# Per-pair split between gathered and matmul-selected fields, start-up id loads, and layer-2 waits in a DLRM tower kernel

A Trainium2 kernel in raw Bass, reviewed for correctness before it was run.

## The reference

~~~python
import numpy as np
import jax
import jax.numpy as jnp
def _softmax(x, axis=-1):
    return jax.nn.softmax(x, axis=axis)
def _gelu(x):
    return jax.nn.gelu(x, approximate=True)
def _silu(x):
    return jax.nn.silu(x)
def _sigmoid(x):
    return jax.nn.sigmoid(x)
def _layernorm(x, axis=-1, eps=1e-05):
    m = jnp.mean(x, axis=axis, keepdims=True)
    v = jnp.var(x, axis=axis, keepdims=True)
    return (x - m) / jnp.sqrt(v + eps)
def _scatter_add(tgt, idx, src, axis=0):
    return tgt.at[idx].add(src)
def _segment_sum(src, seg, n):
    return jax.ops.segment_sum(src, seg, n)
kernel_name = 'mk_dlrm_tower_d1_rec_r8_8c47dd'
def setup_inputs(seed: int=0):
    np.random.seed(seed)
    _w = jnp.asarray
    def _rec_inputs():
        import jax
        import jax.numpy as jnp
        _tk = jax.random.key(seed)
        dense_ctx = jax.random.normal(jax.random.fold_in(_tk, 190), (2048, 16), jnp.float32)
        ids = jnp.stack([jax.random.randint(jax.random.fold_in(_tk, 200 + f), (2048,), 0, v, jnp.int32) for f, v in enumerate([1000, 1000, 1250, 1250, 1000, 1000, 1000, 1000, 1000, 12500, 12500, 1250, 1250, 1250, 1250, 1000, 12500, 1250, 12500, 1000, 1000, 1250, 1000, 1250, 1000, 12500, 12500, 1000, 1250, 12500, 12500, 1000])], axis=1)
        tbl_0 = 0.05 * jax.random.normal(jax.random.fold_in(_tk, 500 + 0), (1000, 256), jnp.float32)
        tbl_1 = 0.05 * jax.random.normal(jax.random.fold_in(_tk, 500 + 1), (1000, 256), jnp.float32)
        tbl_2 = 0.05 * jax.random.normal(jax.random.fold_in(_tk, 500 + 2), (1250, 256), jnp.float32)
        tbl_3 = 0.05 * jax.random.normal(jax.random.fold_in(_tk, 500 + 3), (1250, 256), jnp.float32)
        tbl_4 = 0.05 * jax.random.normal(jax.random.fold_in(_tk, 500 + 4), (1000, 256), jnp.float32)
        tbl_5 = 0.05 * jax.random.normal(jax.random.fold_in(_tk, 500 + 5), (1000, 256), jnp.float32)
        tbl_6 = 0.05 * jax.random.normal(jax.random.fold_in(_tk, 500 + 6), (1000, 256), jnp.float32)
        tbl_7 = 0.05 * jax.random.normal(jax.random.fold_in(_tk, 500 + 7), (1000, 256), jnp.float32)
        tbl_8 = 0.05 * jax.random.normal(jax.random.fold_in(_tk, 500 + 8), (1000, 256), jnp.float32)
        tbl_9 = 0.05 * jax.random.normal(jax.random.fold_in(_tk, 500 + 9), (12500, 256), jnp.float32)
        tbl_10 = 0.05 * jax.random.normal(jax.random.fold_in(_tk, 500 + 10), (12500, 256), jnp.float32)
        tbl_11 = 0.05 * jax.random.normal(jax.random.fold_in(_tk, 500 + 11), (1250, 256), jnp.float32)
        tbl_12 = 0.05 * jax.random.normal(jax.random.fold_in(_tk, 500 + 12), (1250, 256), jnp.float32)
        tbl_13 = 0.05 * jax.random.normal(jax.random.fold_in(_tk, 500 + 13), (1250, 256), jnp.float32)
        tbl_14 = 0.05 * jax.random.normal(jax.random.fold_in(_tk, 500 + 14), (1250, 256), jnp.float32)
        tbl_15 = 0.05 * jax.random.normal(jax.random.fold_in(_tk, 500 + 15), (1000, 256), jnp.float32)
        tbl_16 = 0.05 * jax.random.normal(jax.random.fold_in(_tk, 500 + 16), (12500, 256), jnp.float32)
        tbl_17 = 0.05 * jax.random.normal(jax.random.fold_in(_tk, 500 + 17), (1250, 256), jnp.float32)
        tbl_18 = 0.05 * jax.random.normal(jax.random.fold_in(_tk, 500 + 18), (12500, 256), jnp.float32)
        tbl_19 = 0.05 * jax.random.normal(jax.random.fold_in(_tk, 500 + 19), (1000, 256), jnp.float32)
        tbl_20 = 0.05 * jax.random.normal(jax.random.fold_in(_tk, 500 + 20), (1000, 256), jnp.float32)
        tbl_21 = 0.05 * jax.random.normal(jax.random.fold_in(_tk, 500 + 21), (1250, 256), jnp.float32)
        tbl_22 = 0.05 * jax.random.normal(jax.random.fold_in(_tk, 500 + 22), (1000, 256), jnp.float32)
        tbl_23 = 0.05 * jax.random.normal(jax.random.fold_in(_tk, 500 + 23), (1250, 256), jnp.float32)
        tbl_24 = 0.05 * jax.random.normal(jax.random.fold_in(_tk, 500 + 24), (1000, 256), jnp.float32)
        tbl_25 = 0.05 * jax.random.normal(jax.random.fold_in(_tk, 500 + 25), (12500, 256), jnp.float32)
        tbl_26 = 0.05 * jax.random.normal(jax.random.fold_in(_tk, 500 + 26), (12500, 256), jnp.float32)
        tbl_27 = 0.05 * jax.random.normal(jax.random.fold_in(_tk, 500 + 27), (1000, 256), jnp.float32)
        tbl_28 = 0.05 * jax.random.normal(jax.random.fold_in(_tk, 500 + 28), (1250, 256), jnp.float32)
        tbl_29 = 0.05 * jax.random.normal(jax.random.fold_in(_tk, 500 + 29), (12500, 256), jnp.float32)
        tbl_30 = 0.05 * jax.random.normal(jax.random.fold_in(_tk, 500 + 30), (12500, 256), jnp.float32)
        tbl_31 = 0.05 * jax.random.normal(jax.random.fold_in(_tk, 500 + 31), (1000, 256), jnp.float32)
        _rk = jax.random.fold_in(_tk, 7)
        W_top1 = 0.0441942 * jax.random.normal(jax.random.fold_in(_tk, 801), (512, 512), jnp.float32)
        W_top2 = 0.0441942 * jax.random.normal(jax.random.fold_in(_tk, 802), (512, 256), jnp.float32)
        W_top3 = 0.0625 * jax.random.normal(jax.random.fold_in(_tk, 803), (256, 1), jnp.float32)
        b_top1 = jnp.zeros((512,), jnp.float32)
        b_top2 = jnp.zeros((256,), jnp.float32)
        return (dense_ctx, ids, tbl_0, tbl_1, tbl_2, tbl_3, tbl_4, tbl_5, tbl_6, tbl_7, tbl_8, tbl_9, tbl_10, tbl_11, tbl_12, tbl_13, tbl_14, tbl_15, tbl_16, tbl_17, tbl_18, tbl_19, tbl_20, tbl_21, tbl_22, tbl_23, tbl_24, tbl_25, tbl_26, tbl_27, tbl_28, tbl_29, tbl_30, tbl_31, W_top1, b_top1, W_top2, b_top2, W_top3)
    dense_ctx, ids, tbl_0, tbl_1, tbl_2, tbl_3, tbl_4, tbl_5, tbl_6, tbl_7, tbl_8, tbl_9, tbl_10, tbl_11, tbl_12, tbl_13, tbl_14, tbl_15, tbl_16, tbl_17, tbl_18, tbl_19, tbl_20, tbl_21, tbl_22, tbl_23, tbl_24, tbl_25, tbl_26, tbl_27, tbl_28, tbl_29, tbl_30, tbl_31, W_top1, b_top1, W_top2, b_top2, W_top3 = _rec_inputs()
    def _L0_rec_setup():
        import jax, jax.numpy as jnp
        import numpy as np
        B, N, D = (1024, 32, 256)
        key = jax.random.key(seed)
        x = jax.random.normal(key, (B, N, D), dtype=jnp.float32)
        return {'x': x}
    _L0_rec_all = _L0_rec_setup()
    _L0_rec_in = {k: v for k, v in _L0_rec_all.items() if k in ()}
    del _L0_rec_all
    return {'dense_ctx': dense_ctx, 'ids': ids, 'tbl_0': tbl_0, 'tbl_1': tbl_1, 'tbl_2': tbl_2, 'tbl_3': tbl_3, 'tbl_4': tbl_4, 'tbl_5': tbl_5, 'tbl_6': tbl_6, 'tbl_7': tbl_7, 'tbl_8': tbl_8, 'tbl_9': tbl_9, 'tbl_10': tbl_10, 'tbl_11': tbl_11, 'tbl_12': tbl_12, 'tbl_13': tbl_13, 'tbl_14': tbl_14, 'tbl_15': tbl_15, 'tbl_16': tbl_16, 'tbl_17': tbl_17, 'tbl_18': tbl_18, 'tbl_19': tbl_19, 'tbl_20': tbl_20, 'tbl_21': tbl_21, 'tbl_22': tbl_22, 'tbl_23': tbl_23, 'tbl_24': tbl_24, 'tbl_25': tbl_25, 'tbl_26': tbl_26, 'tbl_27': tbl_27, 'tbl_28': tbl_28, 'tbl_29': tbl_29, 'tbl_30': tbl_30, 'tbl_31': tbl_31, 'W_top1': W_top1, 'b_top1': b_top1, 'W_top2': W_top2, 'b_top2': b_top2, 'W_top3': W_top3}
def reference(dense_ctx, ids, tbl_0, tbl_1, tbl_2, tbl_3, tbl_4, tbl_5, tbl_6, tbl_7, tbl_8, tbl_9, tbl_10, tbl_11, tbl_12, tbl_13, tbl_14, tbl_15, tbl_16, tbl_17, tbl_18, tbl_19, tbl_20, tbl_21, tbl_22, tbl_23, tbl_24, tbl_25, tbl_26, tbl_27, tbl_28, tbl_29, tbl_30, tbl_31, W_top1, b_top1, W_top2, b_top2, W_top3):
    import jax
    import jax.numpy as jnp
    def _L0_rec_ref(x):
        import jax, jax.numpy as jnp
        import numpy as np
        B, N, D = (1024, 32, 256)
        b, n, d = x.shape
        iu, ju = jnp.triu_indices(n, k=1)
        dots = jnp.einsum('bnd,bmd->bnm', x, x)
        return dots[:, iu, ju]
    e = jnp.stack([tbl_0[ids[:, 0]], tbl_1[ids[:, 1]], tbl_2[ids[:, 2]], tbl_3[ids[:, 3]], tbl_4[ids[:, 4]], tbl_5[ids[:, 5]], tbl_6[ids[:, 6]], tbl_7[ids[:, 7]], tbl_8[ids[:, 8]], tbl_9[ids[:, 9]], tbl_10[ids[:, 10]], tbl_11[ids[:, 11]], tbl_12[ids[:, 12]], tbl_13[ids[:, 13]], tbl_14[ids[:, 14]], tbl_15[ids[:, 15]], tbl_16[ids[:, 16]], tbl_17[ids[:, 17]], tbl_18[ids[:, 18]], tbl_19[ids[:, 19]], tbl_20[ids[:, 20]], tbl_21[ids[:, 21]], tbl_22[ids[:, 22]], tbl_23[ids[:, 23]], tbl_24[ids[:, 24]], tbl_25[ids[:, 25]], tbl_26[ids[:, 26]], tbl_27[ids[:, 27]], tbl_28[ids[:, 28]], tbl_29[ids[:, 29]], tbl_30[ids[:, 30]], tbl_31[ids[:, 31]]], axis=1)
    z = _L0_rec_ref(e)
    z = z.reshape(z.shape[0], -1)
    h = jnp.concatenate([z, dense_ctx], axis=1)
    h = jnp.maximum(h @ W_top1 + b_top1, 0.0)
    h = jnp.maximum(h @ W_top2 + b_top2, 0.0)
    y = h @ W_top3
    return y
_drawn_inputs = setup_inputs
def setup_inputs(seed=0):
    import zlib
    import numpy as np
    out = dict(_drawn_inputs(seed))
    spreads = {'b_top1': (0.0, 0.1), 'b_top2': (0.0, 0.1)}
    factors = {}
    for name, (base, spread) in spreads.items():
        noise = np.random.default_rng([zlib.crc32(name.encode()), seed]).standard_normal(out[name].shape)
        drawn = base * np.exp(spread * noise) if base else spread * noise
        out[name] = jnp.asarray(drawn.astype(out[name].dtype))
    for name, factor in factors.items():
        out[name] = (out[name] * factor).astype(out[name].dtype)
    return out
~~~

## The kernel before

This version passed the check below.

~~~python
import concourse.bass as bass
from concourse import mybir
from contextlib import ExitStack
P = 128
D_HALVES = 2
QUAD = 4
PAIR = 2
DMA = 16
SELECTED = (19, 20, 22, 24, 27, 31)
SELECT_CHUNKS = 8
RING = 13
SPRAY = 16
TILED = 2
EARLY = 2
ROWS_AT_ONCE = 2
GATHERED = (2, 0, 0, 0, 0, 0, 0, 0)
SELECT_AFTER = (1, 2, 4, 5)
def field_order(fields):
    return [f for f in range(fields) if f not in SELECTED] + list(SELECTED)
def squares(fields):
    first, side = 0, fields // 2
    while side:
        yield first, side
        first += fields // 2 * side
        side //= 2
def rows_of_w1(fields, features):
    order, rows = field_order(fields), []
    for _, side in squares(fields):
        for b in range(fields // 2 // side):
            for a in range(2 * b * side, (2 * b + 1) * side):
                for c in range((2 * b + 1) * side, (2 * b + 2) * side):
                    i, j = sorted((order[a], order[c]))
                    rows.append(i * (fields - 1) - i * (i - 1) // 2 + j - i - 1)
    return rows + list(range(len(rows), features))
def build(nc, dense_ctx, ids, ids_by_field, table_row_numbers, tables, w1, b1, w2, b2, w3, y):
    f32, i32, u32, f32r = mybir.dt.float32, mybir.dt.int32, mybir.dt.uint32, mybir.dt.float32r
    ALU, ACT = mybir.AluOpType, mybir.ActivationFunctionType
    batch, fields = ids.shape
    width = tables[0].shape[1]
    ctx_width = dense_ctx.shape[1]
    h1, h2 = w1.shape[1], w2.shape[1]
    pairs_of_fields = fields * (fields - 1) // 2
    features = pairs_of_fields + ctx_width
    tiles = batch // P
    groups = P // QUAD
    firsts = fields - 1
    bank_groups = 8
    fills = groups // bank_groups
    fills_each = fills // 2
    k1, m1, m2 = features // P, h1 // P, h2 // P
    assert width == D_HALVES * P and features == k1 * P and fields == groups == P // QUAD
    assert k1 == 4 and m1 == 4 and m2 == 2 and tiles % PAIR == 0 and fills == 4
    order = field_order(fields)
    n_sel = len(SELECTED)
    n_rows = fields - n_sel
    pair_cols = PAIR * P
    select_rows = tables[SELECTED[0]].shape[0] // SELECT_CHUNKS
    part = SELECT_CHUNKS // 2
    sprayed_rows = select_rows // SPRAY * SPRAY
    assert all(tables[f].shape[0] == SELECT_CHUNKS * select_rows for f in SELECTED) and select_rows <= P
    quads = -(-n_rows // QUAD)
    def n_gathered(t):
        return n_rows + GATHERED[t // PAIR]
    rows_before = [sum(n_gathered(i) for i in range(t)) for t in range(tiles)]
    assert len(GATHERED) == tiles // PAIR and max(GATHERED) == GATHERED[0] <= quads * QUAD - n_rows
    def places(t, k):
        return range(k * QUAD, min((k + 1) * QUAD, n_gathered(t)))
    quad_sems = RING // QUAD + 1
    every_quad = [(t, k) for t in range(tiles) for k in range(quads)]
    def slots(g):
        t, k = every_quad[g]
        return [(rows_before[t] + place) % RING for place in places(t, k)]
    quad_of_row = [g for g, (t, k) in enumerate(every_quad) for _ in places(t, k)]
    def rows_landed(g):
        return sum(len(places(*every_quad[i])) for i in range(g % quad_sems, g + 1, quad_sems))
    def jobs(t):
        p = (t + 1) // PAIR
        if p >= tiles // PAIR:
            return []
        own = [(p, i) for i in range(GATHERED[p], n_sel)]
        return own if t == 0 else own[:EARLY] if t % PAIR else own[EARLY:]
    jobs_before = [sum(n_sel - GATHERED[q] for q in range(p)) for p in range(tiles // PAIR + 1)]
    def job_number(p, i):
        return jobs_before[p] + i - GATHERED[p]
    def ids_loads(p, i):
        j = job_number(p, i)
        return len([n for n in range(jobs_before[1], j + 1) if n % 2 == j % 2])
    def jobs_in_bank(bank, p):
        return len(range(bank, jobs_before[p + 1], 2))
    def table_place(i):
        return (i - GATHERED[0]) % n_sel
    def quad_turned(t, at):
        g = t * quads + at + (t % PAIR if t > 1 else 0)
        return g if g < len(every_quad) else None
    last_tile = tiles - 1
    def fills_copied(t):
        return t * fills_each + (fills - fills_each if t == tiles else 0)
    with ExitStack() as ctx:
        def sbuf(name, shape, dt=f32):
            return ctx.enter_context(nc.sbuf_tensor(name, shape, dt))
        def psum(name, shape):
            return ctx.enter_context(nc.psum_tensor(name, shape, f32))
        def sem(name):
            return ctx.enter_context(nc.semaphore(name))
        ids_sb = sbuf("ids_sb", [P, tiles, fields], i32)
        rows = sbuf("rows", [P, RING, width])
        emb_t = [sbuf(f"emb_t{u}", [P, D_HALVES, P, fields]) for u in range(PAIR)]
        dots_sb = sbuf("dots", [P, firsts * groups])
        dots_t_sb = sbuf("dots_t", [P, (fields + 1) * fields])
        hid2_sb = sbuf("hid2_t", [P, m2 * P])
        free_rows = rows[:].rearrange("p r w -> p (r w)")
        spread_at, hid2_at = 4 * width, 9 * width
        assert RING >= 10 and (fields + 1) * fields <= hid2_at - spread_at and firsts * groups <= spread_at
        def dots_of(t):
            return free_rows[:, 0:firsts * groups] if t == last_tile else dots_sb[:]
        def dots_t_of(t):
            return free_rows[:, spread_at:spread_at + (fields + 1) * fields] if t == last_tile else dots_t_sb[:]
        def hid2_of(t):
            words = free_rows[:, hid2_at:hid2_at + m2 * P] if t == last_tile else hid2_sb[:]
            return words.rearrange("p (k s) -> p k s", s=P)
        def packed_of(t):
            return dots_of(t)[:, 0:features]
        def feat_of(t):
            return dots_t_of(t)[:, 0:k1 * P].rearrange("p (k s) -> p k s", s=P)
        def hid1_of(t):
            return dots_t_of(t)[:, k1 * P:(k1 + m1) * P].rearrange("p (k s) -> p k s", s=P)
        def y_of(t):
            return hid2_of(t)[0:1, 0, :]
        ctx_sb = sbuf("ctx_sb", [P, tiles, ctx_width])
        w1_sb = sbuf("w1_sb", [P, k1, h1])
        w2_sb = sbuf("w2_sb", [P, m1, h2])
        w3_sb = sbuf("w3_sb", [P, m2])
        b1_sb = sbuf("b1_sb", [P, m1])
        b2_sb = sbuf("b2_sb", [P, m2])
        ident = sbuf("ident", [P, P])
        sel_high = sbuf("sel_high", [select_rows, n_sel, SELECT_CHUNKS, width], f32r)
        sel_at = -(-nc.sbuf_base // 32) * 32
        sel_low = sbuf("sel_low", [select_rows, n_sel, SELECT_CHUNKS, width], f32r)
        sel_raw = nc.alloc_sbuf_tensor_at("sel_raw", [select_rows, n_sel, SELECT_CHUNKS * width], f32, offset=sel_at)
        sel_ids = [sbuf(f"sel_ids{s}", [P, pair_cols], i32) for s in range(2)]
        first_ids = dots_t_sb[:, 0:4 * pair_cols].rearrange("p (j s) -> p j s", s=pair_cols).bitcast(i32)
        def ids_of(p, i):
            return first_ids[:, i - GATHERED[0], :] if p == 0 else sel_ids[job_number(p, i) % 2][:]
        onehot = sbuf("onehot", [select_rows, SELECT_CHUNKS, pair_cols], f32r)
        row_numbers = sbuf("row_numbers", [select_rows, SELECT_CHUNKS])
        tr_ps = [[psum(f"tr_ps{h}{b}", [P, QUAD, P]) for b in range(2)] for h in range(D_HALVES)]
        gram_ps = [psum(f"gram_ps{k}", [P, QUAD * P]) for k in range(2)]
        sel_ps = [psum(f"sel_ps{b}", [P, D_HALVES, pair_cols]) for b in range(2)]
        def gram_out(t, fill):
            bank = gram_ps[fill % 2][:]
            if t == last_tile:
                bank = (sel_ps[fill][:] if fill < 2 else tr_ps[0][fill - 2][:]).rearrange("p a s -> p (a s)")
            return bank[:, 0:bank_groups * TILED * firsts].rearrange("p (g n) -> p g n", g=bank_groups)
        def mlp_ps(t, k):
            return tr_ps[1][k][:].rearrange("p a s -> p (a s)") if t == last_tile else gram_ps[k][:]
        ids_loaded = [sem(f"ids_loaded{i}") for i in range(2)]
        rows_loaded = [sem(f"rows_loaded{r}") for r in range(quad_sems)]
        tables_loaded = [sem(f"tables_loaded{n}") for n in range(n_sel)]
        numbers_loaded = sem("numbers_loaded")
        tables_high = sem("tables_high")
        tables_split = sem("tables_split")
        first_ids_loaded = sem("first_ids_loaded")
        sel_ids_loaded = [sem(f"sel_ids_loaded{s}") for s in range(2)]
        onehot_built = [sem(f"onehot_built{s}") for s in range(2)]
        half_selected = [sem(f"half_selected{s}") for s in range(2)]
        sel_copied = [[sem(f"sel_copied{b}{u}") for u in range(PAIR)] for b in range(2)]
        weights_loaded = sem("weights_loaded")
        ctx_loaded = sem("ctx_loaded")
        ident_filled = sem("ident_filled")
        ident_ready = sem("ident_ready")
        transposed = [sem(f"transposed{h}") for h in range(D_HALVES)]
        emb_copied = [sem(f"emb_copied{h}") for h in range(D_HALVES)]
        gram_done = [sem(f"gram_done{k}") for k in range(2)]
        dots_copied = [sem(f"dots_copied{k}") for k in range(2)]
        dots_spread = sem("dots_spread")
        packed_ready = [sem(f"packed_ready{k}") for k in range(2)]
        turned = [sem(f"turned{k}") for k in range(2)]
        feat_copied = [sem(f"feat_copied{k}") for k in range(2)]
        layer1_done = [sem(f"layer1_done{k}") for k in range(2)]
        hid1_copied = [sem(f"hid1_copied{k}") for k in range(2)]
        layer2_done = [sem(f"layer2_done{k}") for k in range(2)]
        hid2_copied = [sem(f"hid2_copied{k}") for k in range(2)]
        layer3_done = sem("layer3_done")
        y_copied = sem("y_copied")
        y_stored = sem("y_stored")
        def wait(eng, s, value):
            if value > 0:
                eng.wait_ge(s, value)
        block = ctx.enter_context(nc.Block())
        @block.sync
        def _(sp):
            def load_sel_ids(p, i):
                f = SELECTED[i]
                ids_of_pair = ids_by_field[f:f + 1, p * pair_cols:(p + 1) * pair_cols].to_broadcast([P, pair_cols])
                if p == 0:
                    sp.dma_start(ids_of(p, i), ids_of_pair).then_inc(first_ids_loaded, DMA)
                else:
                    j = job_number(p, i)
                    wait(sp, onehot_built[1], j - 1)
                    sp.dma_start(ids_of(p, i), ids_of_pair).then_inc(sel_ids_loaded[j % 2], DMA)
            def load_table(n):
                table = tables[SELECTED[n]].rearrange("(c p r) w -> p c (r w)", p=select_rows, r=ROWS_AT_ONCE)
                raw = sel_raw[:, n, :].rearrange("p (c x) -> p c x", x=ROWS_AT_ONCE * width)
                sp.dma_start(raw[0:sprayed_rows], table[0:sprayed_rows]).then_inc(tables_loaded[n], DMA)
                sp.dma_start(raw[sprayed_rows:select_rows], table[sprayed_rows:select_rows]
                             ).then_inc(tables_loaded[n], DMA)
            sp.dma_start(ids_sb[:, 0, :], ids[0:P, :]).then_inc(ids_loaded[0], DMA)
            sp.dma_start(ids_sb[:, 1:tiles, :], ids[P:batch, :].rearrange("(t p) f -> p t f", p=P)
                         ).then_inc(ids_loaded[1], DMA)
            sp.dma_start(row_numbers[:], table_row_numbers).then_inc(numbers_loaded, DMA)
            for job in jobs(0):
                load_sel_ids(*job)
            for n in sorted(range(n_sel), key=table_place):
                load_table(n)
            sp.dma_start(w1_sb[:], w1.rearrange("(k p) n -> p k n", p=P)).then_inc(weights_loaded, DMA)
            sp.dma_start(w2_sb[:], w2.rearrange("(k p) n -> p k n", p=P)).then_inc(weights_loaded, DMA)
            sp.dma_start(ctx_sb[:], dense_ctx.rearrange("(t p) n -> p t n", p=P)).then_inc(ctx_loaded, DMA)
            with nc.allow_non_contiguous_dma(reason="columns of a few hundred words, once"):
                sp.dma_start(w3_sb[:], w3.rearrange("(k p) o -> p (k o)", p=P)).then_inc(weights_loaded, DMA)
                sp.dma_start(b1_sb[:], b1.rearrange("(k p) -> p k", p=P)).then_inc(weights_loaded, DMA)
                sp.dma_start(b2_sb[:], b2.rearrange("(k p) -> p k", p=P)).then_inc(weights_loaded, DMA)
            for job in jobs(1):
                load_sel_ids(*job)
            for t in range(1, tiles + 1):
                sooner = 2 if t % PAIR else 1
                for job in jobs(t + 1)[:sooner]:
                    load_sel_ids(*job)
                sp.wait_ge(y_copied, t)
                sp.dma_start(y[(t - 1) * P:t * P, :].rearrange("s o -> o s"), y_of(t - 1)).then_inc(y_stored, DMA)
                for job in jobs(t + 1)[sooner:]:
                    load_sel_ids(*job)
            sp.wait_ge(y_stored, DMA * tiles)
        @block.gpsimd
        def _(pool):
            nc.gpsimd.memset(ident[:], 1.0).then_inc(ident_filled, 1)
            pool.wait_ge(ident_filled, 1)
            nc.gpsimd.affine_select(out=ident[:], in_=ident[:], compare_op=ALU.is_equal, fill=0.0, base=0,
                                    pattern=[[-1, P]], channel_multiplier=1).then_inc(ident_ready, 1)
            freed = 0
            for g, (t, k) in enumerate(every_quad):
                if k == 0 and t < 2:
                    pool.wait_ge(ids_loaded[t], DMA)
                for slot, place in zip(slots(g), places(t, k)):
                    j = rows_before[t] + place - RING
                    if j >= 0 and quad_of_row[j] >= freed:
                        freed = quad_of_row[j] + 1
                        pool.wait_ge(transposed[1], freed)
                    f = order[place]
                    pool.indirect_dma_start(
                        out=rows[:, slot, :], out_offset=None, in_=tables[f],
                        in_offset=bass.IndirectOffsetOnAxis(ap=ids_sb[:, t, f:f + 1].bitcast(u32), axis=0),
                    ).then_inc(rows_loaded[g % quad_sems], DMA)
        @block.tensor
        def _(pe):
            def transpose(g, h):
                if g is None:
                    return
                if h == 0:
                    pe.wait_ge(rows_loaded[g % quad_sems], rows_landed(g) * DMA)
                wait(pe, emb_copied[h], g - 1)
                for j, slot in enumerate(slots(g)):
                    last = nc.tensor.transpose(tr_ps[h][g % 2][:, j, :], rows[:, slot, h * P:(h + 1) * P], ident[:])
                last.then_inc(transposed[h], 1)
            def gram(t, fill):
                u, k, turn_of_bank = t % PAIR, fill % 2, fill // 2
                if fill == 0:
                    for h in range(D_HALVES):
                        pe.wait_ge(emb_copied[h], (t + 1) * quads)
                    for b in range(2):
                        pe.wait_ge(sel_copied[b][u], jobs_in_bank(b, t // PAIR))
                out = gram_out(t, fill)
                if t == last_tile:
                    pass
                elif turn_of_bank:
                    pe.wait_ge(dots_copied[k], t * fills_each + turn_of_bank)
                elif k == 0:
                    wait(pe, y_copied, t)
                else:
                    wait(pe, hid2_copied[1], t)
                for g in range(bank_groups):
                    s = (fill * bank_groups + g) * QUAD
                    for h in range(D_HALVES):
                        for c in range(0, QUAD, TILED):
                            own = emb_t[u][:, h, s + c:s + c + TILED, :]
                            last = nc.tensor.matmul(out[c * fields:(c + TILED) * fields, g, :],
                                                    own.rearrange("p s f -> p (s f)"), own[:, :, 0:firsts],
                                                    start=(h == 0), stop=(h == D_HALVES - 1))
                last.then_inc(gram_done[k], 1)
            def turn(t):
                for k in range(2):
                    pe.wait_ge(dots_copied[k], fills_copied(t + 1))
                    pe.wait_ge(packed_ready[k], t + 1)
                for i in range(k1):
                    k, j = i * 2 // k1, i % (k1 // 2)
                    last = nc.tensor.transpose(mlp_ps(t, k)[:, j * P:(j + 1) * P], packed_of(t)[:, i * P:(i + 1) * P],
                                               ident[:])
                    if j == k1 // 2 - 1:
                        last.then_inc(turned[k], 1)
            def layer1(t):
                for k in range(2):
                    pe.wait_ge(feat_copied[k], t + 1)
                for m in range(m1):
                    k, at = m * 2 // m1, (m % (m1 // 2)) * P
                    for i in range(k1):
                        last = nc.tensor.matmul(mlp_ps(t, k)[:, at:at + P], w1_sb[:, i, m * P:(m + 1) * P],
                                                feat_of(t)[:, i, :], start=(i == 0), stop=(i == k1 - 1))
                    if m % (m1 // 2) == m1 // 2 - 1:
                        last.then_inc(layer1_done[k], 1)
            def layer2(t):
                for k in range(2):
                    pe.wait_ge(hid1_copied[k], t + 1)
                for m in range(m2):
                    for i in range(m1):
                        last = nc.tensor.matmul(mlp_ps(t, m)[:, 0:P], w2_sb[:, i, m * P:(m + 1) * P],
                                                hid1_of(t)[:, i, :], start=(i == 0), stop=(i == m1 - 1))
                    last.then_inc(layer2_done[m], 1)
            def layer3(t):
                for k in range(2):
                    pe.wait_ge(hid2_copied[k], t + 1)
                for i in range(m2):
                    last = nc.tensor.matmul(mlp_ps(t, 0)[0:1, 0:P], w3_sb[:, i:i + 1], hid2_of(t)[:, i, :],
                                            start=(i == 0), stop=(i == m2 - 1))
                last.then_inc(layer3_done, 1)
            def select(job, h):
                if job is None:
                    return
                p, i = job
                j = job_number(p, i)
                if h == 0:
                    if i < GATHERED[0] or p == 0:
                        pe.wait_ge(tables_split, table_place(i) + 1)
                    for u in range(PAIR):
                        wait(pe, sel_copied[j % 2][u], j // 2)
                for half in range(2):
                    if h == 0:
                        pe.wait_ge(onehot_built[half], j + 1)
                    for c in range(half * part, (half + 1) * part):
                        for table in (sel_high, sel_low):
                            last = nc.tensor.matmul(sel_ps[j % 2][:, h, :], table[:, i, c, h * P:(h + 1) * P],
                                                    onehot[:, c, :], start=(c == 0 and table is sel_high),
                                                    stop=(c == SELECT_CHUNKS - 1 and table is sel_low))
                    if h == 1:
                        last.then_inc(half_selected[half], 1)
            def odd_period(t):
                early = (jobs(t) + [None] * EARLY)[:EARLY]
                def turning(at):
                    for h in range(D_HALVES):
                        transpose(quad_turned(t, at), h)
                gram(t - 1, 0)
                select(early[0], 0)
                turning(0)
                gram(t - 1, 1)
                select(early[0], 1)
                turning(1)
                gram(t - 1, 2)
                gram(t - 1, 3)
                turning(2)
                for h in range(D_HALVES):
                    select(early[1], h)
                turn(t - 1)
                turning(3)
                if t == 1:
                    pe.wait_ge(weights_loaded, 5 * DMA)
                layer1(t - 1)
                turning(4)
                layer2(t - 1)
                transpose(quad_turned(t, 5), 0)
                layer3(t - 1)
                transpose(quad_turned(t, 5), 1)
                if t == 1:
                    turning(6)
            def even_period(t):
                late = (jobs(t) + [None] * 4)[:4]
                def turning(at):
                    for h in range(D_HALVES):
                        transpose(quad_turned(t, at), h)
                gram(t - 1, 0)
                gram(t - 1, 1)
                turning(0)
                gram(t - 1, 2)
                gram(t - 1, 3)
                turning(1)
                for h in range(D_HALVES):
                    select(late[0], h)
                turn(t - 1)
                turning(2)
                layer1(t - 1)
                turning(3)
                layer2(t - 1)
                select(late[1], 0)
                layer3(t - 1)
                select(late[1], 1)
                turning(4)
                for h in range(D_HALVES):
                    select(late[2], h)
                turning(5)
                select(late[3], 0)
                turning(6)
                select(late[3], 1)
                turning(7)
            def last_periods():
                t = last_tile
                def turning(at):
                    for h in range(D_HALVES):
                        transpose(quad_turned(t, at), h)
                gram(t - 1, 0)
                turning(0)
                gram(t - 1, 1)
                turning(1)
                gram(t - 1, 2)
                gram(t - 1, 3)
                turning(2)
                turn(t - 1)
                turning(3)
                layer1(t - 1)
                turning(4)
                turning(5)
                for fill in range(fills):
                    gram(t, fill)
                layer2(t - 1)
                turn(t)
                layer1(t)
                layer3(t - 1)
                layer2(t)
                layer3(t)
            pe.wait_ge(ident_ready, 1)
            first_jobs = jobs(0)
            for g in range(quads):
                for h in range(D_HALVES):
                    transpose(g, h)
                if g in SELECT_AFTER:
                    for h in range(D_HALVES):
                        select(first_jobs[SELECT_AFTER.index(g)], h)
            for t in range(1, last_tile, PAIR):
                odd_period(t)
                even_period(t + 1)
            last_periods()
        def emb_copy(eng, h, copy, g):
            if g is None:
                return
            (t, k) = every_quad[g]
            at = places(t, k)
            eng.wait_ge(transposed[h], g + 1)
            copy(emb_t[t % PAIR][:, h, :, at[0]:at[-1] + 1].rearrange("p (g s) f -> p f s g", s=QUAD),
                 tr_ps[h][g % 2][:, 0:len(at), :].rearrange("p f (s g) -> p f s g", s=QUAD)
                 ).then_inc(emb_copied[h], 1)
        def sel_copy(copy, job, u):
            p, i = job
            j = job_number(p, i)
            copy(emb_t[u][:, :, :, n_rows + i].rearrange("p h (g s) -> p h s g", s=QUAD),
                 sel_ps[j % 2][:, :, u * P:(u + 1) * P].rearrange("p h (s g) -> p h s g", s=QUAD)
                 ).then_inc(sel_copied[j % 2][u], 1)
        def dots_block(copy, t, fill, s):
            dots = dots_of(t).rearrange("p (f g) -> p f g", g=groups)
            own, at = slice(s * fields, (s + 1) * fields), s % TILED * firsts
            return copy(dots[own, :, fill * bank_groups:(fill + 1) * bank_groups].rearrange("p f g -> p g f"),
                        gram_out(t, fill)[own, :, at:at + firsts])
        def dots_copy(eng, k, copy, t, turn_of_bank):
            fill = 2 * turn_of_bank + k
            eng.wait_ge(gram_done[k], t * fills_each + turn_of_bank + 1)
            for s in range(QUAD):
                last = dots_block(copy, t, fill, s)
            last.then_inc(dots_copied[k], 1)
        def last_dots_copy(eng, who, copy, fill):
            eng.wait_ge(gram_done[fill % 2], last_tile * fills_each + fill // 2 + 1)
            for s in range(who * QUAD // 2, (who + 1) * QUAD // 2):
                last = dots_block(copy, last_tile, fill, s)
            last.then_inc(dots_copied[who], 1)
        def pack_copy(who, copy, t):
            packed = packed_of(t)
            if who == 0:
                copy(packed[:, pairs_of_fields:], ctx_sb[:, t, :])
            for first, side in squares(fields):
                if (side == fields // 2) == (who == 1):
                    count = fields // 2 // side
                    seen = dots_t_of(t).rearrange("p (b x) -> p b x", b=count)[:, :, 0:side * fields]
                    seen = seen.rearrange("p b (i j) -> p b i j", j=fields)[:, :, :, side:2 * side]
                    to = packed[:, first:first + count * side * side]
                    last = copy(to.rearrange("p (b i j) -> p b i j", b=count, j=side), seen)
            last.then_inc(packed_ready[who], 1)
        def turn_copy(eng, k, copy, t):
            eng.wait_ge(turned[k], t + 1)
            half = slice(k * k1 // 2, (k + 1) * k1 // 2)
            copy(feat_of(t)[:, half, :], mlp_ps(t, k)[:, 0:k1 // 2 * P].rearrange("p (k s) -> p k s", s=P)
                 ).then_inc(feat_copied[k], 1)
        def layer1_copy(eng, k, bias_relu, t):
            eng.wait_ge(layer1_done[k], t + 1)
            for j in range(m1 // 2):
                m = k * m1 // 2 + j
                last = bias_relu(hid1_of(t)[:, m, :], mlp_ps(t, k)[:, j * P:(j + 1) * P], b1_sb[:, m:m + 1])
            last.then_inc(hid1_copied[k], 1)
        def layer2_copy(eng, k, bias_relu, t):
            eng.wait_ge(layer2_done[k], t + 1)
            if k == 0 and t != last_tile:
                wait(eng, y_stored, t * DMA)
            bias_relu(hid2_of(t)[:, k, :], mlp_ps(t, k)[:, 0:P], b2_sb[:, k:k + 1]).then_inc(hid2_copied[k], 1)
        @block.vector
        def _(dve):
            copy = nc.vector.tensor_copy
            def bias_relu(out, x, bias):
                return nc.vector.tensor_scalar(out, x, bias, 0.0, ALU.add, ALU.max)
            def split_table(at):
                n = (at + GATHERED[0]) % n_sel
                dve.wait_ge(tables_high, at + 1)
                nc.vector.tensor_tensor(sel_low[:, n].rearrange("p c w -> p (c w)"), sel_raw[:, n, :],
                                        sel_high[:, n].rearrange("p c w -> p (c w)").bitcast(f32), ALU.subtract
                                        ).then_inc(tables_split, 1)
            def build_onehot(job, half):
                if job is None:
                    return
                j = job_number(*job)
                if half == 0:
                    if job[0] == 0:
                        dve.wait_ge(numbers_loaded, DMA)
                        dve.wait_ge(first_ids_loaded, len(jobs(0)) * DMA)
                    else:
                        dve.wait_ge(sel_ids_loaded[j % 2], ids_loads(*job) * DMA)
                wait(dve, half_selected[half], j)
                for c in range(part):
                    at = half * part + c
                    last = nc.vector.tensor_scalar(onehot[:, at, :], ids_of(*job)[0:select_rows, :],
                                                   row_numbers[:, at:at + 1], None, ALU.is_equal)
                last.then_inc(onehot_built[half], 1)
            def spread(t):
                for k in range(2):
                    dve.wait_ge(dots_copied[k], fills_copied(t + 1))
                nc.vector.transpose(dots_t_of(t)[:, 0:firsts * fields], dots_of(t)).then_inc(dots_spread, 1)
            def y_copy(t):
                dve.wait_ge(layer3_done, t + 1)
                copy(y_of(t), mlp_ps(t, 0)[0:1, 0:P]).then_inc(y_copied, 1)
            def turn_dots(t):
                spread(t)
                dve.wait_ge(dots_spread, t + 1)
                pack_copy(0, copy, t)
            def odd_period(t):
                early = (jobs(t) + [None] * EARLY)[:EARLY]
                next_late = (jobs(t + 1) + [None])[0]
                def emb(at):
                    emb_copy(dve, 0, copy, quad_turned(t, at))
                dots_copy(dve, 0, copy, t - 1, 0)
                emb(0)
                build_onehot(early[1], 0)
                build_onehot(early[1], 1)
                emb(1)
                dots_copy(dve, 0, copy, t - 1, 1)
                emb(2)
                turn_dots(t - 1)
                turn_copy(dve, 0, copy, t - 1)
                emb(3)
                layer1_copy(dve, 0, bias_relu, t - 1)
                build_onehot(next_late, 0)
                emb(4)
                layer2_copy(dve, 0, bias_relu, t - 1)
                build_onehot(next_late, 1)
                emb(5)
                y_copy(t - 1)
                if t == 1:
                    emb(6)
            def even_period(t):
                late = (jobs(t) + [None] * 4)[:4]
                next_early = (jobs(t + 1) + [None])[0]
                def emb(at):
                    emb_copy(dve, 0, copy, quad_turned(t, at))
                after = [late[i + 1] if late[i + 1:] and late[i + 1] else next_early if late[i] else None
                         for i in range(4)]
                dots_copy(dve, 0, copy, t - 1, 0)
                emb(0)
                dots_copy(dve, 0, copy, t - 1, 1)
                for job in jobs(t - 1):
                    dve.wait_ge(gram_done[1], t * fills_each)
                    sel_copy(copy, job, 1)
                emb(1)
                turn_dots(t - 1)
                turn_copy(dve, 0, copy, t - 1)
                emb(2)
                build_onehot(after[0], 0)
                layer1_copy(dve, 0, bias_relu, t - 1)
                build_onehot(after[0], 1)
                emb(3)
                layer2_copy(dve, 0, bias_relu, t - 1)
                y_copy(t - 1)
                build_onehot(after[1], 0)
                build_onehot(after[1], 1)
                emb(4)
                build_onehot(after[2], 0)
                build_onehot(after[2], 1)
                emb(5)
                emb(6)
                build_onehot(after[3], 0)
                build_onehot(after[3], 1)
                emb(7)
            def last_periods():
                t = last_tile
                def emb(at):
                    emb_copy(dve, 0, copy, quad_turned(t, at))
                dots_copy(dve, 0, copy, t - 1, 0)
                emb(0)
                emb(1)
                dots_copy(dve, 0, copy, t - 1, 1)
                emb(2)
                turn_dots(t - 1)
                turn_copy(dve, 0, copy, t - 1)
                emb(3)
                layer1_copy(dve, 0, bias_relu, t - 1)
                emb(4)
                emb(5)
                for fill in range(fills):
                    last_dots_copy(dve, 0, copy, fill)
                turn_dots(t)
                turn_copy(dve, 0, copy, t)
                layer2_copy(dve, 0, bias_relu, t - 1)
                layer1_copy(dve, 0, bias_relu, t)
                y_copy(t - 1)
                layer2_copy(dve, 0, bias_relu, t)
                y_copy(t)
            first_jobs = jobs(0) + jobs(1)[:1]
            for half in range(2):
                build_onehot(first_jobs[0], half)
            emb_copy(dve, 0, copy, 0)
            emb_copy(dve, 0, copy, 1)
            split_table(0)
            split_table(1)
            for half in range(2):
                build_onehot(first_jobs[1], half)
            emb_copy(dve, 0, copy, 2)
            split_table(2)
            for half in range(2):
                build_onehot(first_jobs[2], half)
            emb_copy(dve, 0, copy, 3)
            emb_copy(dve, 0, copy, 4)
            split_table(3)
            for half in range(2):
                build_onehot(first_jobs[3], half)
            emb_copy(dve, 0, copy, 5)
            split_table(4)
            for half in range(2):
                build_onehot(first_jobs[4], half)
            emb_copy(dve, 0, copy, 6)
            for at in range(5, n_sel):
                split_table(at)
            dve.wait_ge(weights_loaded, 5 * DMA)
            dve.wait_ge(ctx_loaded, DMA)
            for t in range(1, last_tile, PAIR):
                odd_period(t)
                even_period(t + 1)
            last_periods()
        @block.scalar
        def _(act):
            copy = nc.scalar.copy
            def bias_relu(out, x, bias):
                return nc.scalar.activation(out, x, ACT.Relu, bias=bias)
            def high_table(at):
                n = (at + GATHERED[0]) % n_sel
                act.wait_ge(tables_loaded[n], 2 * DMA)
                copy(sel_high[:, n].rearrange("p c w -> p (c w)"), sel_raw[:, n, :]).then_inc(tables_high, 1)
            def copy_selected(t, job):
                if job is None:
                    return
                act.wait_ge(half_selected[1], job_number(*job) + 1)
                for u in range(1 if t % PAIR else PAIR):
                    sel_copy(copy, job, u)
            def turn_dots(t):
                act.wait_ge(dots_spread, t + 1)
                pack_copy(1, copy, t)
            def odd_period(t):
                early = (jobs(t) + [None] * EARLY)[:EARLY]
                def emb(at):
                    emb_copy(act, 1, copy, quad_turned(t, at))
                emb(0)
                dots_copy(act, 1, copy, t - 1, 0)
                emb(1)
                dots_copy(act, 1, copy, t - 1, 1)
                emb(2)
                if early[0]:
                    act.wait_ge(gram_done[0], t * fills_each)
                copy_selected(t, early[0])
                turn_dots(t - 1)
                turn_copy(act, 1, copy, t - 1)
                copy_selected(t, early[1])
                emb(3)
                layer1_copy(act, 1, bias_relu, t - 1)
                emb(4)
                layer2_copy(act, 1, bias_relu, t - 1)
                emb(5)
                if t == 1:
                    emb(6)
            def even_period(t):
                late = (jobs(t) + [None] * 4)[:4]
                def emb(at):
                    emb_copy(act, 1, copy, quad_turned(t, at))
                dots_copy(act, 1, copy, t - 1, 0)
                emb(0)
                dots_copy(act, 1, copy, t - 1, 1)
                emb(1)
                turn_dots(t - 1)
                turn_copy(act, 1, copy, t - 1)
                copy_selected(t, late[0])
                emb(2)
                layer1_copy(act, 1, bias_relu, t - 1)
                emb(3)
                layer2_copy(act, 1, bias_relu, t - 1)
                copy_selected(t, late[1])
                emb(4)
                emb(5)
                copy_selected(t, late[2])
                emb(6)
                copy_selected(t, late[3])
                emb(7)
            def last_periods():
                t = last_tile
                def emb(at):
                    emb_copy(act, 1, copy, quad_turned(t, at))
                emb(0)
                dots_copy(act, 1, copy, t - 1, 0)
                emb(1)
                dots_copy(act, 1, copy, t - 1, 1)
                emb(2)
                turn_dots(t - 1)
                turn_copy(act, 1, copy, t - 1)
                emb(3)
                layer1_copy(act, 1, bias_relu, t - 1)
                emb(4)
                emb(5)
                for fill in range(fills):
                    last_dots_copy(act, 1, copy, fill)
                layer2_copy(act, 1, bias_relu, t - 1)
                turn_dots(t)
                turn_copy(act, 1, copy, t)
                layer1_copy(act, 1, bias_relu, t)
                layer2_copy(act, 1, bias_relu, t)
            first_jobs = jobs(0)
            emb_copy(act, 1, copy, 0)
            emb_copy(act, 1, copy, 1)
            high_table(0)
            high_table(1)
            copy_selected(0, first_jobs[0])
            emb_copy(act, 1, copy, 2)
            high_table(2)
            copy_selected(0, first_jobs[1])
            emb_copy(act, 1, copy, 3)
            emb_copy(act, 1, copy, 4)
            high_table(3)
            copy_selected(0, first_jobs[2])
            emb_copy(act, 1, copy, 5)
            high_table(4)
            copy_selected(0, first_jobs[3])
            emb_copy(act, 1, copy, 6)
            for at in range(5, n_sel):
                high_table(at)
            act.wait_ge(weights_loaded, 5 * DMA)
            for t in range(1, last_tile, PAIR):
                odd_period(t)
                even_period(t + 1)
            last_periods()
def kernel(**inputs):
    import numpy as np
    import concourse.bacc as bacc
    from concourse.bass_utils import run_bass_kernel_spmd
    nc = bacc.Bacc("TRN2", target_bir_lowering=False, num_devices=1)
    arrays, aps = {}, {}
    for name, a in list(inputs.items()):
        a = np.ascontiguousarray(a)
        inputs[name] = a
    inputs["ids_by_field"] = np.ascontiguousarray(inputs["ids"].T)
    rows = inputs[f"tbl_{SELECTED[0]}"].shape[0] // SELECT_CHUNKS
    numbers = np.arange(rows * SELECT_CHUNKS, dtype=np.float32)
    numbers = numbers.reshape(SELECT_CHUNKS // ROWS_AT_ONCE, rows, ROWS_AT_ONCE)
    inputs["table_row_numbers"] = np.ascontiguousarray(numbers.transpose(1, 0, 2)).reshape(rows, SELECT_CHUNKS)
    inputs["W_top1"] = inputs["W_top1"][rows_of_w1(inputs["ids"].shape[1], inputs["W_top1"].shape[0])]
    for name, a in inputs.items():
        arrays[f"in_{name}"] = a
        aps[name] = nc.dram_tensor(f"in_{name}", a.shape, mybir.dt.from_np(a.dtype), kind="ExternalInput").ap()
    batch, fields = inputs["ids"].shape
    y = nc.dram_tensor("out_y", (batch, 1), mybir.dt.float32, kind="ExternalOutput").ap()
    build(nc, aps["dense_ctx"], aps["ids"], aps["ids_by_field"], aps["table_row_numbers"],
          [aps[f"tbl_{f}"] for f in range(fields)],
          aps["W_top1"], aps["b_top1"], aps["W_top2"], aps["b_top2"], aps["W_top3"], y)
    r = run_bass_kernel_spmd(nc, [arrays], core_ids=[0])
    return r.results[0]["out_y"]
~~~

## The change

The kernel looks up some fields by row gather and others by one-hot matmul against SBUF-resident tables. The change lets tile pairs 1 and 2 gather one selected field as well, so the early periods carry one select job fewer. Each first-pair id load gets its own semaphore and is issued next to its table, and the first two loads into `sel_ids` go out early without waiting. Layer 2 starts on the first half of the hidden vector as soon as that half is copied, and one embedding copy moves ahead of a one-hot build.

~~~diff
--- before.py
+++ after.py
@@ -12,9 +12,9 @@
 SPRAY = 16
 TILED = 2
 EARLY = 2
 ROWS_AT_ONCE = 2
-GATHERED = (2, 0, 0, 0, 0, 0, 0, 0)
+GATHERED = (2, 1, 1, 0, 0, 0, 0, 0)
 SELECT_AFTER = (1, 2, 4, 5)
 def field_order(fields):
     return [f for f in range(fields) if f not in SELECTED] + list(SELECTED)
 def squares(fields):
@@ -158,9 +158,9 @@
         tables_loaded = [sem(f"tables_loaded{n}") for n in range(n_sel)]
         numbers_loaded = sem("numbers_loaded")
         tables_high = sem("tables_high")
         tables_split = sem("tables_split")
-        first_ids_loaded = sem("first_ids_loaded")
+        first_ids_loaded = [sem(f"first_ids_loaded{j}") for j in range(len(jobs(0)))]
         sel_ids_loaded = [sem(f"sel_ids_loaded{s}") for s in range(2)]
         onehot_built = [sem(f"onehot_built{s}") for s in range(2)]
         half_selected = [sem(f"half_selected{s}") for s in range(2)]
         sel_copied = [[sem(f"sel_copied{b}{u}") for u in range(PAIR)] for b in range(2)]
@@ -192,12 +192,13 @@
             def load_sel_ids(p, i):
                 f = SELECTED[i]
                 ids_of_pair = ids_by_field[f:f + 1, p * pair_cols:(p + 1) * pair_cols].to_broadcast([P, pair_cols])
                 if p == 0:
-                    sp.dma_start(ids_of(p, i), ids_of_pair).then_inc(first_ids_loaded, DMA)
+                    sp.dma_start(ids_of(p, i), ids_of_pair).then_inc(first_ids_loaded[i - GATHERED[0]], DMA)
                 else:
                     j = job_number(p, i)
-                    wait(sp, onehot_built[1], j - 1)
+                    if j >= jobs_before[1] + 2:
+                        sp.wait_ge(onehot_built[1], j - 1)
                     sp.dma_start(ids_of(p, i), ids_of_pair).then_inc(sel_ids_loaded[j % 2], DMA)
             def load_table(n):
                 table = tables[SELECTED[n]].rearrange("(c p r) w -> p c (r w)", p=select_rows, r=ROWS_AT_ONCE)
                 raw = sel_raw[:, n, :].rearrange("p (c x) -> p c x", x=ROWS_AT_ONCE * width)
@@ -207,20 +208,21 @@
             sp.dma_start(ids_sb[:, 0, :], ids[0:P, :]).then_inc(ids_loaded[0], DMA)
             sp.dma_start(ids_sb[:, 1:tiles, :], ids[P:batch, :].rearrange("(t p) f -> p t f", p=P)
                          ).then_inc(ids_loaded[1], DMA)
             sp.dma_start(row_numbers[:], table_row_numbers).then_inc(numbers_loaded, DMA)
-            for job in jobs(0):
-                load_sel_ids(*job)
+            first_jobs = jobs(0) + jobs(1)
             for n in sorted(range(n_sel), key=table_place):
+                if table_place(n) < len(first_jobs):
+                    load_sel_ids(*first_jobs[table_place(n)])
                 load_table(n)
             sp.dma_start(w1_sb[:], w1.rearrange("(k p) n -> p k n", p=P)).then_inc(weights_loaded, DMA)
             sp.dma_start(w2_sb[:], w2.rearrange("(k p) n -> p k n", p=P)).then_inc(weights_loaded, DMA)
             sp.dma_start(ctx_sb[:], dense_ctx.rearrange("(t p) n -> p t n", p=P)).then_inc(ctx_loaded, DMA)
             with nc.allow_non_contiguous_dma(reason="columns of a few hundred words, once"):
                 sp.dma_start(w3_sb[:], w3.rearrange("(k p) o -> p (k o)", p=P)).then_inc(weights_loaded, DMA)
                 sp.dma_start(b1_sb[:], b1.rearrange("(k p) -> p k", p=P)).then_inc(weights_loaded, DMA)
                 sp.dma_start(b2_sb[:], b2.rearrange("(k p) -> p k", p=P)).then_inc(weights_loaded, DMA)
-            for job in jobs(1):
+            for job in first_jobs[n_sel:]:
                 load_sel_ids(*job)
             for t in range(1, tiles + 1):
                 sooner = 2 if t % PAIR else 1
                 for job in jobs(t + 1)[:sooner]:
@@ -306,12 +308,12 @@
                                                 feat_of(t)[:, i, :], start=(i == 0), stop=(i == k1 - 1))
                     if m % (m1 // 2) == m1 // 2 - 1:
                         last.then_inc(layer1_done[k], 1)
             def layer2(t):
-                for k in range(2):
-                    pe.wait_ge(hid1_copied[k], t + 1)
                 for m in range(m2):
                     for i in range(m1):
+                        if m == 0 and i % (m1 // 2) == 0:
+                            pe.wait_ge(hid1_copied[i * 2 // m1], t + 1)
                         last = nc.tensor.matmul(mlp_ps(t, m)[:, 0:P], w2_sb[:, i, m * P:(m + 1) * P],
                                                 hid1_of(t)[:, i, :], start=(i == 0), stop=(i == m1 - 1))
                     last.then_inc(layer2_done[m], 1)
             def layer3(t):
@@ -511,9 +513,9 @@
                 j = job_number(*job)
                 if half == 0:
                     if job[0] == 0:
                         dve.wait_ge(numbers_loaded, DMA)
-                        dve.wait_ge(first_ids_loaded, len(jobs(0)) * DMA)
+                        dve.wait_ge(first_ids_loaded[j], DMA)
                     else:
                         dve.wait_ge(sel_ids_loaded[j % 2], ids_loads(*job) * DMA)
                 wait(dve, half_selected[half], j)
                 for c in range(part):
@@ -632,11 +634,11 @@
             for half in range(2):
                 build_onehot(first_jobs[3], half)
             emb_copy(dve, 0, copy, 5)
             split_table(4)
+            emb_copy(dve, 0, copy, 6)
             for half in range(2):
                 build_onehot(first_jobs[4], half)
-            emb_copy(dve, 0, copy, 6)
             for at in range(5, n_sel):
                 split_table(at)
             dve.wait_ge(weights_loaded, 5 * DMA)
             dve.wait_ge(ctx_loaded, DMA)
~~~

## The check

The check is the build for the chip, then a run in the instruction-level simulator with its race detector on. The run must end, and the outputs must be finite and agree with the reference within bounds. The ways it can end:

A. it passes
B. a data race: two accesses to the same memory (SBUF, PSUM or DRAM) that nothing orders, a PSUM bank conflict among them
C. a semaphore race: a wait that different increments can meet, or an increment or clear that is not ordered with a wait and can change what the wait sees
D. deadlock or hang: instructions wait on each other for ever, whether the build finds the cycle, the simulator stops, or the run times out
E. NaN or inf turns up in an output or on the way
F. wrong values: finite, but they differ from the reference by more than the check allows
G. a read of memory that was never written or still holds another tile's data, or an access out of bounds
H. the build refuses the kernel: no space, an operand or instruction that the hardware rules do not allow, or a check of the builder such as low-precision accumulation
I. the chip stops the program with an error

## The review, before the run

**Job numbering, the widest effect.** With `GATHERED = (2, 1, 1, 0, ...)`, `jobs_before` becomes 0, 4, 9, 14, 20, 26, 32, 38, 44. Pair 2 therefore starts on an odd job, and its early jobs 9 and 10 use banks 1 and 0.
- `select` waits `sel_copied[j % 2][u] >= j // 2`, which counts earlier jobs of the same parity for either parity.
- `jobs_in_bank` gives 5 and 4 for pair 1 (jobs 0,2,4,6,8 and 1,3,5,7), and 7 and 7 for pair 2. Each job is copied once per `u`, so the counts match.
- Job 11 needs job 9's `u=1` copy. The vector engine makes it in `even_period(4)` after gram 3. PE reaches `select(late[0], 0)` only after issuing that gram, so there is no cycle.

**One-hot build order.** In `even_period(2)`, `late` is jobs 6, 7, 8, None and `after` evaluates to 7, 8, 9, None. `odd_period(3)` builds 10 and 11, and `even_period(4)` builds 12, 13, 14. The sequence has no gap or repeat. Each build waits `half_selected[half] >= j`, matching PE's order.

**Id buffers.** Jobs 4 and 5 are the first users of `sel_ids[0]` and `sel_ids[1]`, because pair 0 uses `first_ids`. Skipping the wait below `jobs_before[1] + 2` = 6 is safe. Job 6 waits `onehot_built[1] >= 5`, meaning job 4 is built. `ids_loads` gives job 9 the value 3 (loads 5, 7, 9). A later load cannot meet an earlier wait, since it is issued only after that buffer was consumed.

**First ids.** `first_ids_loaded[i - GATHERED[0]]` and `first_ids_loaded[j]` use the same index 0..3. All four are waited on before `spread(0)` overwrites `dots_t_sb`. `first_jobs` has six entries for six table places, so each load is issued once and `first_jobs[n_sel:]` is empty.

**SP loop against y stores.**
- t=1: loads 6 and 7, store 0, load 8.
- t=2: load 9 (needs job 7 built), store 1, load 10.
- t=3: loads 11 and 12, store 2, load 13.
- t=4: load 14 (needs job 12 built, which precedes `y_copy(3)`), store 3, load 15.

Every `y_stored` wait in `layer2_copy` is for a store SP can already reach. No deadlock.

**Ring of gathered rows.** Last quads now hold 4, 3 or 2 rows. Four consecutive quads hold 16, 15 or 14 rows, all above `RING` = 13. The first row of quad g+4 therefore lies 13 after a row of quad g (offset 3, 2 or 1) and waits for quad g's transposes. Shared `rows_loaded` semaphores cannot be met by later increments, and `rows_landed` uses the real lengths.

**Embedding columns.** Place 26 is `SELECTED[0]`, written by `emb_copy` as 24:27. Jobs (1,1) to (1,5) write columns 27 to 31. All 32 columns are written for every tile. A column that changes writer is ordered by the previous gram: ACT has waited on both `gram_done` counts, and the vector engine waits `gram_done[1] >= t * fills_each`.

**Tables.** Job (1,1) uses table 1 at place 5 and waits `tables_split >= 6`. The vector engine's `split_table(5)` precedes `odd_period(1)` and depends on no gram. Table 0 is first used by (3,0), which still waits for 5.

**Layer 2, least trusted.** At m=0, i=0 PE waits only for `hid1_copied[0]`. It then reads hidden blocks 0 and 1 (vector-written) and writes bank `mlp_ps(t, 0)`, whose layer-1 reader was the vector engine. ACT may still be reading `mlp_ps(t, 1)`, another bank, and writing blocks 2 and 3. The wait at i=2 covers those blocks and comes before m=1 writes bank 1. The PSUM page's bank rule is kept, and pausing an accumulation group is harmless because nothing else writes that bank.

**Start-up reorder.** `emb_copy(dve, 0, copy, 6)` needs transpose 6, which follows select of job 3, whose one-hot and table split come earlier. Safe.

**Build and numerics.** The assert holds (2 == 2 <= 2). Three more semaphores bring the total to roughly sixty. There is no new SBUF or PSUM, and the arithmetic is unchanged.

Chances: A 92%, B 2%, C 1.5%, D 2%, E 0.3%, F 1%, G 0.5%, H 0.5%, I 0.2%.
Forecast: A.

## The result

The version passed the check. It also gave the right result on a Trainium2 chip.

## Which parts matter

Each of these was run through the same check:

- the change without its part at lines 310 to 314 (from `for k in range(2):`) of the kernel before: passed the check

## Why

The riskiest effect of `GATHERED = (2, 1, 1, 0, 0, 0, 0, 0)` is the new job numbering. `jobs_before` becomes 0, 4, 9, 14, 20 and so on, so pair 2 starts on an odd job. The counts hold because they are computed from the job number and not from the place in the pair. `wait(pe, sel_copied[j % 2][u], j // 2)` asks for all earlier jobs of the same parity, whichever parity a pair starts on. `jobs_in_bank` gives 5 and 4 for pair 1 and 7 and 7 for pair 2, and each job is copied once for each `u`. A formula that assumed each pair adds equally many jobs to both banks would have asked for one copy too many or too few after pair 1 (not run).

One place to check for a cycle is job 11, which takes bank 1 after job 9. Job 9's copy for `u = 1` is made by the vector engine in `even_period(4)`, behind `dve.wait_ge(gram_done[1], t * fills_each)`. In PE order all four `gram(t - 1, ...)` calls come before `select(late[0], 0)`. The holder therefore needs only work that PE has already issued.

The id loads lose a wait and keep the one that matters. Jobs 4 and 5 are the first users of `sel_ids[0]` and `sel_ids[1]`, so `if j >= jobs_before[1] + 2:` lets SP issue them without waiting for a build. Job 6 reuses the buffer of job 4 and waits for `onehot_built[1]` to reach 5, which means jobs 0 to 4 are built. A threshold of 7 would have let load 6 overwrite ids that the one-hot build of job 4 might still be reading (not run).

The first four loads now have one semaphore each, indexed `i - GATHERED[0]` by SP and `j` by the vector engine, both 0 to 3. Waiting for `(j + 1) * DMA` on the old shared semaphore would not have been the same. The Trainium skill's page "DMA: Bandwidth & Descriptors" says that increments of two transfers in flight can fill one count before the first has landed.

The gather ring survives the shorter tails. A tile's last quad has 4, 3 or 2 rows, so four quads in a row hold 16, 15 or 14. The first row of quad g+4 reuses a slot of quad g at offset 3, 2 or 1, also where quad g is itself the short one. Hence `pool.wait_ge(transposed[1], freed)` holds back every increment of g+4 on the shared `rows_loaded` semaphore until PE has passed quad g.

Column 26 of pairs 1 and 2 comes from the gather, as `places` and `emb_copy` follow `n_gathered`. Their jobs start at `i = 1` and write columns 27 to 31. In each tile every column is filled by one of the two paths, the gather or a select job.

In layer 2, `hid1_copied[0]` guards hidden blocks 0 and 1 and also frees bank `mlp_ps(t, 0)`, whose layer-1 output only the vector engine reads. The wait at `i = 2` comes before blocks 2 and 3 are read and before `m = 1` writes the bank that ACT reads. Had both halves of layer 1 shared one bank, the early write could have met ACT's read (not run). The run with the old layer 2 in place also passed, so this part is neither needed for the pass nor harmful to it.

The other parts were not taken out one at a time. That each of them is safe rests on the counts above and on the pass of the whole. No figure shows how much time the change saves.

## On a chip

This version also gave the right result on a Trainium2 chip, so nothing is left unsettled for that run. One run shows one order of DMA completions, while the skill's DMA page says completion is not first-in first-out per issuing engine; for the id loads, the per-load semaphores of the first pair and the buffer waits on `sel_ids` do not depend on that order.

## The review in hindsight

The forecast was right. The step that decided it was recomputing the job table: "`jobs_before` becomes 0, 4, 9, 14, 20, 26, 32, 38, 44. Pair 2 therefore starts on an odd job". From there the bank counts of pairs 1 and 2, the id count of job 9, the one-hot builds of periods 2 to 4 and the first four turns of the SP loop were checked with real numbers.

The place it trusted least, layer 2, was closed with the right reason: the two halves of layer 1 lie in two banks with one reader each, so one semaphore frees both the hidden blocks and the bank. The run with the old layer 2 passed as well, which agrees that this part does not decide the outcome. The offset argument for the ring did not say outright that it also covers a short quad g, but the offsets it gave (2 in three rows, 1 in two) do fit. No real flaw was found.

## What to carry to other kernels

When a table of counts becomes uneven, recompute every running number it feeds and check each parity-indexed bank, buffer and semaphore at the first group that starts on the other parity. When a wait is split so that work starts on half of its input, check at least two things for the early half: the data it reads and the PSUM bank it overwrites. When several loads in flight together are to be awaited one by one, give each its own semaphore, since DMA completions on a shared one can mix.
